# A change to a kernel

A Trainium2 kernel in raw Bass. Each change is traced through the code before it is run; then its result is given, and at the end why.

## The inputs

The reference program's inputs, by name, type and shape:

~~~text
x: float32 [8, 112, 256]
ctx_1024: float32 [8, 375, 256]
g_xattn: float32 [2]
g_ffn: float32 [2]
L0_xattn_Wq: float32 [256, 256]
L0_xattn_Wkv: float32 [256, 512]
L0_xattn_Wp: float32 [256, 256]
L0_xattn_bp: float32 [256]
L0_xattn_ln_g: float32 [16]
L0_xattn_ln_b: float32 [16]
L0_ffn_weight: float32 [256, 256]
L0_ffn_aux_weight1: float32 [256, 256]
L0_ffn_aux_weight2: float32 [256, 256]
L0_ffn_bias: float32 [256]
L1_xattn_Wq1: float32 [256, 512]
L1_xattn_Wk1: float32 [256, 512]
L1_xattn_Wv1: float32 [256, 512]
L1_xattn_Wk2: float32 [256, 512]
L1_xattn_Wv2: float32 [256, 512]
L1_xattn_Wo: float32 [512, 256]
L1_xattn_bo: float32 [256]
L1_ffn_gate_w: float32 [8, 256]
L1_ffn_gate_up_proj: float32 [8, 2048, 256]
L1_ffn_down_proj: float32 [8, 256, 1024]
~~~

## The kernel

This version passes the check below. Parts that the changes do not touch are left out, as marked.

~~~python
import numpy as np
import concourse.bass as bass
from concourse import mybir
from contextlib import ExitStack
F = mybir.dt.float32
FR = mybir.dt.float32r
I32 = mybir.dt.int32
U32 = mybir.dt.uint32
ALU = mybir.AluOpType
ACT = mybir.ActivationFunctionType
AX = mybir.AxisListType
NB, NQ, NC, D = 8, 112, 375, 256
H0, H1 = 16, 8
NT = NB * NQ
NE, NI = 8, 1024
KT1 = [(0, 112), (112, 125), (237, 125), (362, 125)]
KT0 = [(0, 125), (125, 125), (250, 125)]
EPS = 1e-5
class Queue:
    def __init__(self, sem):
        self.sem, self.n, self.items, self.guard = sem, 0, [], []
    def put(self, make, *waits):
        self.n += 1
        self.items.append((make, flat(waits), (self.sem, 1)))
        return (self.sem, self.n)
    def dma(self, count, make, *waits):
        count.n += 16
        self.items.append((make, flat(waits), (count.sem, 16)))
        return (count.sem, count.n)
    def control(self, make):
        self.items.append((make, None, None))
    def issue(self, eng):
        seen = [{}]
        for make, waits, inc in self.items:
            if waits is None:
                make(eng, seen)
                continue
            for sem, value in waits:
                if seen[-1].get(sem.name, 0) < value:
                    eng.wait_ge(sem, value)
                    seen[-1][sem.name] = value
            make(eng).then_inc(*inc)
def f_(ap):
    return ap.bitcast(F)
def matmul3(e, out, a, b, start, stop):
    (ah, al), (bh, bl) = a, b
    e.matmul(out, ah, bh, start=start, stop=False)
    e.matmul(out, ah, bl, start=False, stop=False)
    return e.matmul(out, al, bh, start=False, stop=stop)
class Count:
    def __init__(self, sem):
        self.sem, self.n = sem, 0
def flat(x):
    if x is None:
        return []
    if isinstance(x, list) or (isinstance(x, tuple) and not (len(x) == 2 and isinstance(x[1], int))):
        return [t for y in x for t in flat(y)]
    return [x]
class Ring:
    def __init__(self, slots):
        self.slots, self.idle, self.free = list(slots), list(range(len(slots))), [[] for _ in slots]
    def take(self):
        k = self.idle.pop(0)
        return self.slots[k], self.free[k], k
    def release(self, k, *tokens):
        self.free[k] = flat(tokens)
        self.idle.append(k)
def build(nc, A, out):
    ctx = ExitStack()
    with ctx:
        def sb(name, shape, dt=F):
            return ctx.enter_context(nc.sbuf_tensor(name, shape, dt))
        def sem(name):
            return ctx.enter_context(nc.semaphore(name))
        def overlay(size, *groups):
            made = {}
            for group in groups:
                with ExitStack() as own:
                    for name, n, dt in group:
                        made[name] = own.enter_context(nc.sbuf_tensor(name, [128, n], dt))
            sb(groups[0][0][0] + "_all", [128, size])
            return made
        pe, act, dve, pool, sp = (Queue(sem(n)) for n in ("s_pe", "s_act", "s_dve", "s_pool", "s_sp"))
        ps = ctx.enter_context(nc.psum_tensor("ps", [128, 8, 512], F))
        ident = sb("ident", [128, 128])
        X = sb("X", [NQ, NB, D])
        XN = sb("XN", [NQ, NB, D])
        st = sb("st", [NQ, NB, 6])
        mv = sb("mv", [NQ, NB, 2])
        ve = sb("ve", [NQ, NB])
        rstd = sb("rstd", [NQ, NB])
        mhalf = sb("mhalf", [128, 48])
        gt = sb("gt", [128, 4])
        tg = sb("tg", [128, 4])
        w1n = ("Wq1", "Wk1", "Wv1", "Wk2", "Wv2")
        B = overlay(30720,
# ... lines 97 to 104 left out
        def tile(name, *shape):
            a = B[name][0:shape[0], :]
            if len(shape) == 3:
                a = a.rearrange("p (a b) -> p a b", a=shape[1])
            if len(shape) == 4:
                a = a.rearrange("p (a b c) -> p a b c", a=shape[1], b=shape[2])
            return a
        CT, ZT = tile("CT", 128, 2, 3000), tile("ZT", 128, 1024)
        QM = [tile(f"QM{i}", 128, H0, NQ) for i in range(2)]
# ... lines 114 to 116 left out
        KK = [tile(f"KK{i}", 128, 8, 488) for i in range(2)]
        QL = [tile(f"QL{i}", 128, 2, 8, NQ) for i in range(2)]
        VV = [tile(f"VV{i}", 125, 4, 512) for i in range(2)]
        W1 = {n: tile(n, 128, 2, 512) for n in w1n}
        WO = tile("WO", 128, 4, 256)
        WR, WL = [B[f"WR{i}"] for i in range(3)], [B[f"WL{i}"] for i in range(3)]
        WH = [B[f"WH{i}"] for i in range(2)]
        WS, XGf = overlay(3584, [("WS", 3584, F)], [("XGf", 2048, FR)]).values()
        XTf, XTo = overlay(1792, [("XT", 1792, F)], [("XTo", 1536, FR)]).values()
        XT = XTf[:, :].rearrange("p (a b) -> p a b", a=2)
        def cols(o, a, b):
            return WS[:, o:o + a * b].rearrange("p (a b) -> p a b", a=a)
        Wq0, Wkv, Wp = cols(0, 2, 256), cols(512, 2, 512), cols(1536, 2, 256)
        FW = [cols(2048 + 512 * i, 2, 256) for i in range(3)]
        GW = sb("GW", [128, 2, NE])
# ... lines 132 to 134 left out
        PF = sb("P", [128, 1536])
        P = PF[0:NQ, :].rearrange("p (a b) -> p a b", a=3)
        PT = sb("PT", [128, 8, 448])
# ... lines 138 to 147 left out
        def load(q, make, *waits):
            nsem[0] += 1
            return q.dma(Count(sem(f"s_in{nsem[0]}")), make, *waits)
        l_x = load(sp, lambda e: e.dma_start(X[:, :, :], A["x"].rearrange("b p d -> p b d")))
        l_wq = load(sp, lambda e: e.dma_start(Wq0[:, :, :], A["L0_xattn_Wq"].rearrange("(k p) n -> p k n", p=128)))
# ... lines 153 to 170 left out
        xs = nc.dram_tensor("xs", [NE * NT, D], F).ap()
        ys = nc.dram_tensor("ys", [NE * NT, D], F).ap()
        c_z = dve.put(lambda e: e.memset(ZT, 0.0))
        n_z = Count(sem("s_zero"))
        zeroed = []
        def zero_fill(*waits):
            for dst in (xs, ys):
                dz = dst.rearrange("(p r) d -> p (r d)", p=128)
                for i in range(14):
                    t = sp.dma(n_z, lambda e, i=i, dz=dz: e.dma_start(dz[:, i * 1024:(i + 1) * 1024], ZT), c_z, waits)
            zeroed.append(t)
        c_id0 = pool.put(lambda e: e.memset(ident[:, :], 0.0))
        c_id = pool.put(lambda e: e.affine_select(out=ident[:, :], in_=ident[:, :], compare_op=ALU.not_equal,
                                                  fill=1.0, base=0, pattern=[[-1, 128]], channel_multiplier=1), c_id0)
        c_mh = pool.put(lambda e: e.memset(mhalf[:, :], -0.5))
        c = pool.put(lambda e: e.iota(mi[:, 0:1], pattern=[[0, 1]], base=0, channel_multiplier=1))
        c = dve.put(lambda e: e.tensor_scalar(mi[:, 1:2], mi[:, 0:1], 16, None, ALU.bitwise_and), c)
        c = dve.put(lambda e: e.tensor_copy(mk[:, 0:1], mi[:, 1:2]), c)
# ... lines 189 to 192 left out
        for i in range(2):
            c = pool.put(lambda e, i=i: e.memset(V0[i], 0.0))
            v0h = V0[i].rearrange("p b (h d) -> p (b h) d", d=32)
            c_v1.append(pool.put(lambda e, v0h=v0h: e.memset(v0h[:, :, 16:17], 1.0), c))
            c_kp.append(dve.put(lambda e, i=i: e.tensor_copy(K0[i][:, :, 375:376], ZT[:, 0:8].unsqueeze(2)), c_z))
        c_tg = act.put(lambda e: e.activation(tg[:, :], gt[:, :], ACT.Tanh), l_gx, l_gf)
        c_g4 = dve.put(lambda e: e.tensor_scalar(G4, G, 4.0, None, ALU.mult), l_gb)
        c_b4 = dve.put(lambda e: e.tensor_scalar(B4, Bt, 4.0, None, ALU.mult), l_gb2)
        def center(W, load_tok):
            toks = []
            for k in range(2):
                w = W[:, k, 0:256].rearrange("p (h d) -> p h d", d=16)
                s, u = S2[:, 0:16], S2[:, 16:32]
                a = dve.put(lambda e, w=w, s=s: e.tensor_reduce(s, w, AX.X, ALU.add), load_tok, toks)
                b = dve.put(lambda e, s=s, u=u: e.tensor_scalar(u, s, 1.0 / 16, None, ALU.mult), a, toks)
                c = dve.put(lambda e, w=w, u=u: e.tensor_tensor(
                    w, w, u.unsqueeze(2).to_broadcast([128, 16, 16]), ALU.subtract), b)
                toks = [c]
            return toks
# ... lines 212 to 216 left out
        def later(fn):
            pending.append(fn)
        def run_pending():
            now, pending[:] = pending[:], []
            for fn in now:
                fn()
        def norm_stats(b, *waits):
            a = dve.put(lambda e: e.bn_stats(st[:, b, :], X[:, b, :]), waits)
            a = dve.put(lambda e: e.bn_aggr(mv[:, b, :], st[:, b, :]), a, waits)
            a = pool.put(lambda e: e.tensor_scalar(ve[:, b:b + 1], mv[:, b, 1:2], EPS, None, ALU.add), a)
            rsw[b] = pool.put(lambda e: e.tensor_tensor(rstd[:, b:b + 1], ve[:, b:b + 1], mhalf[0:NQ, 0:1], ALU.pow),
                              a, c_mh)
        def norm_apply(b):
            xnw[b] = dve.put(lambda e: e.tensor_scalar(XN[:, b, :], X[:, b, :], mv[:, b, 0:1], rstd[:, b:b + 1],
                                                       ALU.subtract, ALU.mult), rsw[b], xnr.get(b))
# ... lines 232 to 238 left out
            def copied():
                c = act.put(lambda e: e.activation(XT[:, :, b * NQ:(b + 1) * NQ],
                                                   ps[:, bk, 0:2 * NQ].rearrange("p (k n) -> p k n", k=2), ACT.Copy),
                            t, xtr.get(b))
                misc.release(r, c)
                xtw[b] = c
# ... lines 245 to 248 left out
        def head_norm(get, n, g, be_, store):
            st_ = {}
            def products():
# ... lines 252 to 254 left out
                def squares():
# ... lines 256 to 258 left out
                    def stats():
                        b = dve.put(lambda e: e.tensor_reduce(
                            ss[0:n, i, :], sq[0:n, i, :].rearrange("p (h d) -> p h d", d=16), AX.X, ALU.add), a, fr)
                        d = pool.put(lambda e: e.tensor_scalar(sv[0:n, i, :], ss[0:n, i, :], 1.0 / 16, EPS,
                                                               ALU.mult, ALU.add), b, fr)
                        d = pool.put(lambda e: e.tensor_tensor(sr[0:n, i, :], sv[0:n, i, :], mhalf[0:n, 0:16],
                                                               ALU.pow), d, c_mh)
                        st_["sq"] = (i, ri, k, rk, b, c, d)
                    later(stats)
                later(squares)
            def scaled():
                i, ri, k, rk, b, c, d = st_["sq"]
                v = kn[0:n, k, :].rearrange("p (h d) -> p h d", d=16)
                a = dve.put(lambda e: e.tensor_tensor(
                    v, v, sr[0:n, i, :].unsqueeze(2).to_broadcast([n, 16, 16]), ALU.mult), c, d)
                sqq.release(ri, a, b)
                a = pool.put(lambda e: e.tensor_tensor(kn[0:n, k, :], kn[0:n, k, :], g[0:n, :], ALU.mult),
                             a, l_gb, c_g4)
                a = pool.put(lambda e: e.tensor_tensor(kn[0:n, k, :], kn[0:n, k, :], be_[0:n, :], ALU.add),
                             a, l_gb2, c_b4)
                st_["kn"] = (k, rk, a)
            def parts():
# ... lines 281 to 283 left out
                if g is G:
                    o = KHL[0:n, s, :, :].rearrange("p g (r v d) -> p g r v d", r=2, v=2)
                    hi, lo = o[:, :, :, 0, :], o[:, :, :, 1, :]
                else:
                    o = KHL[0:n, s, :, :].rearrange("p g (v r d) -> p g v r d", r=2, v=2)
                    hi, lo = o[:, :, 0, :, :], o[:, :, 1, :, :]
                a = act.put(lambda e: e.activation(hi.bitcast(FR), x, ACT.Copy), a, hfr)
                def low():
                    c = dve.put(lambda e: e.tensor_tensor(lo, x, hi, ALU.subtract), a, hfr)
                    knq.release(rk, a, c)
                    store([a, c], s, rs)
# ... lines 295 to 297 left out
        def at(step, fn):
            events.setdefault(step, []).append(fn)
        def kv_plan(b):
            buf = b % 2
            qk[b], vv[b] = [], []
            lct = l_ct[0 if b < 1 else 1]
            hl = {}
            def key_products(j):
                off = b * NC + j * 125
                bk, fr, r = misc.take()
                for k in range(2):
                    t = pe.put(lambda e, k=k: e.matmul(ps[0:125, bk, 0:256], CT[:, k, off:off + 125],
                                                       Wkv[:, k, 0:256], start=(k == 0), stop=(k == 1)),
                               lct, w_kv, fr)
                return bk, r, t
            def query_products():
                bk, fr, r = misc.take()
                for k in range(2):
                    t = pe.put(lambda e, k=k: e.matmul(ps[0:NQ, bk, 0:256], XT[:, k, b * NQ:(b + 1) * NQ],
                                                       Wq0[:, k, :], start=(k == 0), stop=(k == 1)),
                               xtw[b], w_q, fr)
                xtr[b] = t
                return bk, r, t
            def values(j):
# ... lines 322 to 327 left out
                def copied():
                    v = act.put(lambda e: e.activation(
                        V0[buf][:, j, :].rearrange("p (h d) -> p h d", d=32)[:, :, 0:16],
                        ps[0:125, bk, 0:256].rearrange("p (h d) -> p h d", d=16), ACT.Copy),
                        t, c_v1, vfree[b - 2] if b > 1 else None)
                    misc.release(r, v)
                    vv[b].append(v)
                later(copied)
            def spread(j, c):
                tok, s, rs = hl[j]
                m = NQ if j is None else 125
                bk, fr, r = misc.take()
                for g in range(4):
# ... lines 341 to 346 left out
                def copied():
# ... lines 348 to 351 left out
                        def second():
                            w.append(dve.put(lambda e: e.tensor_scalar(
                                qv[:, 4 * c:4 * c + 4, 1, :], src, mk[:, 1:2], None, ALU.mult), t, c_mk, w, free_))
                            misc.release(r, w)
                            qk[b].extend(w)
# ... lines 357 to 359 left out
                    if c == 0:
                        w = act.put(lambda e: e.activation(o, src, ACT.Copy), t, free_)
                    else:
                        w = dve.put(lambda e: e.tensor_copy(o, src), t, free_)
                    misc.release(r, w)
# ... lines 365 to 367 left out
            for j, when in ((0, -8), (1, -4), (None, 0), (2, 4)):
                get = query_products if j is None else (lambda j=j: key_products(j))
                n, g, be_ = (NQ, G4, B4) if j is None else (125, G, Bt)
                steps = head_norm(get, n, g, be_, lambda tok, s, rs, j=j: hl.update({j: (tok, s, rs)}))
                for fn, d in zip(steps, (0, 5, 7)):
# ... lines 373 to 378 left out
            for j, when in enumerate((5, 8, 13)):
                at(base + when, lambda j=j: values(j))
        def kv1_gen(b, over):
            n, buf = NB + b, b % 2
            kf = [sfree[n - 2], over]
            qk[n], vv[n] = [], []
            xb = XT[:, :, b * NQ:(b + 1) * NQ]
            if b < 2:
                qk[n].append(dve.put(lambda e: e.tensor_copy(KK[buf][:, :, 487:488], mhalf[:, 0:8].unsqueeze(2)),
                                     kf, c_mh))
            for f in range(4):
# ... lines 390 to 398 left out
                def copied(f=f, bk=bk, r=r, t=t):
                    half_ = [(slice(64 * i, 64 * i + 64), slice(64 - 64 * i, 128 - 64 * i)) for i in range(2)]
                    a = [act.put(lambda e, i=i, hi=hi: e.activation(
                        KK[buf][hi, 2 * f + i, 0:487], ps[hi, bk, 0:487], ACT.Copy), t, kf)
                        for i, (hi, lo) in enumerate(half_)]
                    c = [dve.put(lambda e, i=i, hi=hi, lo=lo: e.tensor_tensor(
                        KK[buf][lo, 2 * f + i, 0:487], ps[hi, bk, 0:487], f_(KK[buf][hi, 2 * f + i, 0:487]),
                        ALU.subtract), a[i], kf) for i, (hi, lo) in enumerate(half_)]
                    qk[n].extend(a + c)
                    misc.release(r, c)
# ... lines 409 to 411 left out
            for f in range(4):
                for k in range(2):
                    t = pe.put(lambda e, k=k, f=f, bk=bk: e.matmul(
                        ps[:, bk, f * NQ:(f + 1) * NQ], W1["Wq1"][:, k, f * 128:(f + 1) * 128], xb[:, k, :],
                        start=(k == 0), stop=(k == 1)), fr, l_w1["Wq1"], xtw[b])
            qf = [kf, vfree[n - 2]] if b == 0 else kf
            def q_copied(bk=bk, r=r, t=t):
                for i in range(2):
# ... lines 420 to 432 left out
            yield
            vf = [vfree[n - 2], over, zeroed]
            for j in range(4):
                bk, fr, r = misc.take()
                rows = NQ if j == 0 else 125
                for k in range(2):
                    if j == 0:
# ... lines 440 to 442 left out
                        xtr[b] = t
                    else:
                        off = b * NC + (j - 1) * 125
                        t = pe.put(lambda e, k=k, bk=bk, off=off: e.matmul(
                            ps[0:125, bk, :], CT[:, k, off:off + 125], W1["Wv2"][:, k, :],
                            start=(k == 0), stop=(k == 1)), fr, l_w1["Wv2"], l_ct)
                def v_copied(j=j, bk=bk, r=r, t=t, rows=rows):
                    c = act.put(lambda e: e.activation(VV[buf][0:rows, j, :], ps[0:rows, bk, :], ACT.Copy), t, vf)
                    misc.release(r, c)
                    vv[n].append(c)
                later(v_copied)
                yield
        SR, TR = Ring([0, 1]), Ring([2, 3])
        PR, PTR = Ring([0, 1, 2]), Ring(range(8))
        MR = Ring([0, 1, 2])
# ... lines 458 to 460 left out
        HA = S2[:, 2048:2496].rearrange("p (i c n) -> p i c n", i=2, c=2)
        HB = S2[:, 2496:2944].rearrange("p (i c n) -> p i c n", i=2, c=2)
        def shape_of(n):
            return (0, n, H0, KT0, 4, NC) if n < NB else (1, n - NB, H1, KT1, 2, NQ + NC)
        def stage_s(n, h):
            layer, b, heads, kts, group, nk = shape_of(n)
            buf = b % 2
            bk, fr, r = SR.take()
            if layer == 0:
                t = pe.put(lambda e: e.matmul(ps[0:NQ, bk, 0:376], QM[buf][:, h, :], K0[buf][:, h // 2, :],
                                              start=True, stop=True), fr, qk[n], c_kp)
            else:
                for v in range(2):
                    t = pe.put(lambda e, v=v: e.matmul(ps[0:NQ, bk, 0:488], QL[buf][:, v, h, :], KK[buf][:, h, :],
# ... lines 475 to 481 left out
            if layer == 0:
                a = act.put(lambda e: e.activation(P[:, p, 0:nk], ps[0:NQ, bk, 0:nk], ACT.Exp,
                                                   bias=nm[:, m:m + 1]), a, pfr)
            else:
                a = act.put(lambda e: e.activation(P[:, p, 0:nk], ps[0:NQ, bk, 0:nk], ACT.Exp,
                                                   bias=nm[:, m:m + 1], accum_out=rsum[:, buf, h:h + 1]),
# ... lines 488 to 491 left out
        def stage_t(n, h):
# ... lines 493 to 501 left out
            if h % 2 == 0 or (layer == 0 and h % 4 != 1):
                c = act.put(lambda e: e.activation(PT[0:125, s, 0:w], ps[0:125, bk, 0:w], ACT.Copy), t, pfr)
            else:
                c = dve.put(lambda e: e.tensor_copy(PT[0:125, s, 0:w], ps[0:125, bk, 0:w]), t, pfr)
            TR.release(r, c)
            info[("t", n, h)] = (c, s, sr_)
        def stage_v(n, h0):
            layer, b, heads, kts, group, nk = shape_of(n)
            buf = b % 2
            if layer == 0:
                for j, (o, w) in enumerate(kts):
                    for i in range(group):
                        h = h0 + i
                        c, s, sr_ = info[("t", n, h)]
                        t = pe.put(lambda e, j=j, i=i, s=s, h=h: e.matmul(
                            ps[32 * i:32 * i + 32, 4, (h // 4) * NQ:(h // 4) * NQ + NQ],
                            V0[buf][:, j, h * 32:h * 32 + 32], PT[0:125, s, j * NQ:(j + 1) * NQ],
                            start=(j == 0), stop=(j == 2), tile_position=(0, 32 * i)), c, obfree[0], vv[n])
            else:
                for i in range(group):
                    h = h0 + i
# ... lines 523 to 534 left out
        def residual(b, bk, bi, gi, t, r, tanh=False):
# ... lines 536 to 539 left out
            def added(a=a):
                a = dve.put(lambda e: e.scalar_tensor_tensor(X[:, b, :], tt[:, i, :], tg[0:NQ, gi:gi + 1],
                                                             X[:, b, :], ALU.mult, ALU.add), a, c_tg, xnw[b])
                ttf[i] = a
                norm_stats(b, a)
            def tanhed():
                c = act.put(lambda e: e.activation(tt[:, i, :], tt[:, i, :], ACT.Tanh), a)
                later(lambda: added(c))
            if tanh:
                later(tanhed)
            else:
                added()
        def tail_gen(n, t):
            layer, b, heads, kts, group, nk = shape_of(n)
            yield
            if layer == 0:
# ... lines 556 to 570 left out
                misc.release(r, a)
            else:
                a = dve.put(lambda e: e.reciprocal(rd[:, 0:8], rsum[:, b % 2, :]), info[("p", n, 7)][0], awt[0])
                a = dve.put(lambda e: e.tensor_tensor(
# ... lines 575 to 580 left out
            yield
            nt = 2 if layer == 0 else 4
            bk2, fr, r = misc.take()
            for i in range(nt):
# ... lines 585 to 591 left out
            bk3, fr, r = misc.take()
            W, lw, bi, gi = (Wp, l_wp, 0, 0) if layer == 0 else (WO, l_wo, 2, 1)
            for i in range(nt):
                t = pe.put(lambda e, i=i: e.matmul(ps[0:NQ, bk3, 0:256], aT[:, i * NQ:(i + 1) * NQ], W[:, i, :],
# ... lines 596 to 599 left out
            yield
            for _ in range(2 if layer == 0 else 0):
                yield
            norm_apply(b)
# ... lines 604 to 613 left out
            for stage, dst, free_ in ((0, HA[:, i], haf), (1, HB[:, i], hbf)):
# ... lines 615 to 624 left out
                if stage == 0:
                    xtr[b] = t
                else:
                    haf[i] = t
                cur, src = c, dst
# ... lines 630 to 639 left out
            yield
            for _ in range(2 if layer == 0 else 0):
                yield
            norm_apply(b)
            yield
            transposed(b)
        R = {n: sb("r_" + n, [NQ, NB, NE]) for n in ("p", "e1", "o1", "e2", "o2", "p2", "m", "t", "u")}
        r1 = {n: sb("q_" + n, [NQ, NB]) for n in ("mx", "z", "v1", "v2", "a", "b", "w1", "w2", "s1", "s2", "d")}
        i1, i2 = sb("i1", [NQ, NB], U32), sb("i2", [NQ, NB], U32)
        cnt = sb("cnt", [NQ, NE], I32)
        dec = sb("dec", [NQ, NE])
        ebase = sb("ebase", [NQ, NE])
        base_ = sb("base", [NQ, 2, NE])
        ebi = sb("ebi", [NQ, 2, NE], I32)
        tri, ones = sq[0:NQ, 0, 0:NQ], sq[0:NQ, 1, 0:NQ]
        n_sc = Count(sem("s_scatter"))
        con, base_tok, scattered, w_toks = {}, [None], [None], []
        V = lambda f, *w: dve.put(f, *w)
        def router_constants():
            c1 = pool.put(lambda e: e.iota(ebi[:, 0, :], pattern=[[NT, NE]], base=0, channel_multiplier=0))
            c2 = pool.put(lambda e: e.iota(ebi[:, 1, :], pattern=[[-1, NE]], base=NE, channel_multiplier=0))
            c1 = pool.put(lambda e: e.tensor_copy(ebase[:, :], ebi[:, 0, :]), c1)
            con["dec"] = pool.put(lambda e: e.tensor_copy(dec[:, :], ebi[:, 1, :]), c2)
            base_tok[0] = pool.put(lambda e: e.tensor_copy(base_[:, 0, :], ebase[:, :]), c1)
            con["ones"] = c3 = pool.put(lambda e: e.memset(ones[:, :], 1.0), qk[NB - 1])
            con["tri"] = pool.put(lambda e: e.affine_select(out=tri[:, :], in_=ones[:, :], compare_op=ALU.is_ge,
                                                            fill=0.0, base=-1, pattern=[[1, NQ]],
                                                            channel_multiplier=-1), c3)
        def route(b):
            r = {n: R[n][:, b, :] for n in R}
            q = {n: r1[n][:, b:b + 1] for n in r1}
            bk, fr, rr = misc.take()
            for k in range(2):
                t = pe.put(lambda e, k=k: e.matmul(ps[0:NQ, bk, 0:8], XT[:, k, b * NQ:(b + 1) * NQ], GW[:, k, :],
                                                   start=(k == 0), stop=(k == 1)), xtw[b], l_gw, fr)
            yield
            a = V(lambda e: e.tensor_reduce(q["mx"], ps[0:NQ, bk, 0:8], AX.X, ALU.max), t)
            a = V(lambda e: e.tensor_scalar(r["t"], ps[0:NQ, bk, 0:8], q["mx"], None, ALU.subtract), a)
            misc.release(rr, a)
            a = act.put(lambda e: e.activation(r["u"], r["t"], ACT.Exp), a)
            yield
            a = V(lambda e: e.tensor_reduce(q["z"], r["u"], AX.X, ALU.add), a)
            a = V(lambda e: e.reciprocal(q["d"], q["z"]), a)
            a = V(lambda e: e.tensor_scalar(r["p"], r["u"], q["d"], None, ALU.mult), a)
            def first_of(src, v, eq, mx, oh, a):
                a = V(lambda e: e.tensor_reduce(v, src, AX.X, ALU.max), a)
                a = V(lambda e: e.scalar_tensor_tensor(eq, src, v, dec[:, :], ALU.is_equal, ALU.mult), a, con["dec"])
                a = V(lambda e: e.tensor_reduce(mx, eq, AX.X, ALU.max), a)
                return V(lambda e: e.tensor_scalar(oh, eq, mx, None, ALU.is_equal), a)
            a = first_of(r["p"], q["v1"], r["e1"], q["a"], r["o1"], a)
            a = V(lambda e: e.scalar_tensor_tensor(r["p2"], r["o1"], -2.0, r["p"], ALU.mult, ALU.add), a)
            yield
            a = first_of(r["p2"], q["v2"], r["e2"], q["b"], r["o2"], a)
            m_tok = V(lambda e: e.tensor_tensor(r["m"], r["o1"], r["o2"], ALU.add), a)
            yield
            bk2, fr, rr2 = misc.take()
            pe.put(lambda e: e.matmul(ps[0:NQ, bk2, 0:8], tri[:, :], r["m"], start=True, stop=True),
                   m_tok, con["tri"], fr)
            t = pe.put(lambda e: e.matmul(ps[0:NQ, bk2, 8:16], ones[:, :], r["m"], start=True, stop=True),
                       con["ones"])
            a = V(lambda e: e.tensor_tensor(q["s1"], q["v1"], q["v2"], ALU.add), m_tok)
            a = V(lambda e: e.reciprocal(q["s2"], q["s1"]), a)
            V(lambda e: e.tensor_tensor(q["w1"], q["v1"], q["s2"], ALU.mult), a)
            w_toks.append(V(lambda e: e.tensor_tensor(q["w2"], q["v2"], q["s2"], ALU.mult), a))
            yield
            i, j = b % 2, 1 - b % 2
            a = V(lambda e: e.tensor_tensor(r["u"], ps[0:NQ, bk2, 0:8], base_[:, i, :], ALU.add), t, base_tok[0])
            c = V(lambda e: e.tensor_tensor(base_[:, j, :], ps[0:NQ, bk2, 8:16], base_[:, i, :], ALU.add),
                  t, base_tok[0], a)
            misc.release(rr2, c)
            base_tok[0] = c
            slots = []
            for oh, s_, i_ in ((r["o1"], q["a"], i1), (r["o2"], q["b"], i2)):
                a = V(lambda e, oh=oh: e.tensor_tensor(r["t"], r["u"], oh, ALU.mult), a)
                a = V(lambda e, s_=s_: e.tensor_reduce(s_, r["t"], AX.X, ALU.add), a)
                a = V(lambda e, s_=s_, i_=i_: e.tensor_copy(i_[:, b:b + 1], s_), a)
                slots.append(a)
            for i_, tok in zip((i1, i2), slots):
                scattered[0] = pool.dma(n_sc, lambda e, i_=i_: e.indirect_dma_start(
                    xs, bass.IndirectOffsetOnAxis(ap=i_[:, b:b + 1], axis=0), XN[:, b, :], None),
                    tok, xnw[b], zeroed)
        lag_t, lag_v = 2, 4
        items = [(n, h) for n in range(2 * NB) for h in range(shape_of(n)[2])]
        first = {n: items.index((n, 0)) for n in range(2 * NB)}
        for b in range(NB):
            kv_plan(b)
        at(first[1] + 1, lambda: zero_fill(qk[1]))
        for b in range(NB):
            g, base = [None], first[NB + b - 1]
            def begin(b=b, g=g):
                g[0] = kv1_gen(b, qk[NB - 1] if b < 2 else [])
            def more(g=g):
                next(g[0], None)
            whens = (0, 2, 4, 5, 7, 9, 10, 12, 14) if b == 0 else (0, 1, 2, 3, 4, 4, 5, 6, 7)
            at(base + whens[0], begin)
            for w in whens:
                at(base + w, more)
        at(first[NB] + 1, router_constants)
        pre_free = []
        at(first[2 * NB - 1], lambda: pre_free.append((pe.sem, pe.n)))
        tails = []
        for s in range(min(events), len(items) + lag_v + 1):
            run_pending()
            if 0 <= s < len(items):
                stage_s(*items[s])
            if 0 <= s - lag_t < len(items):
                stage_t(*items[s - lag_t])
            if 0 <= s - lag_v < len(items):
                n2, h2 = items[s - lag_v]
                group = shape_of(n2)[4]
                if h2 % group == group - 1:
                    g = stage_v(n2, h2 - group + 1)
                    if g is not None:
                        next(g)
                        tails.append(g)
            for g in list(tails):
                if next(g, 0) == 0:
                    tails.remove(g)
            for fn in events.get(s, ()):
                fn()
        big_free = [vfree[2 * NB - 1]]
        wfree_ = {i: pre_free if i < 5 else big_free for i in range(6)}
        while tails or pending:
            run_pending()
            for g in list(tails):
                if next(g, 0) == 0:
                    tails.remove(g)
        big_free = [(pe.sem, pe.n)]
        wfree_[5] = big_free
        xt3 = list(xtw.values())
        ln3 = list(xnw.values())
        w_sem = [Count(sem(f"s_wg{i}")) for i in range(9)]
        wraw, wl = {}, {}
        wread = {}
        def load_expert(e_):
            i = e_ % 3
            for c, (o, n, src) in enumerate(((0, 2048, A["gupT"][e_, :, 0:2048]), (2048, 2048, A["gupT"][e_, :, 2048:4096]),
                                             (4096, 2048, A["dwnT"][e_]))):
                wraw[(e_, c)] = sp.dma(w_sem[3 * i + c], lambda e, o=o, n=n, src=src: e.dma_start(WR[i][:, o:o + n], src),
                                       wfree_[min(3 * e_ + c, 5)] if e_ < 2 else big_free, wread.get(e_ - 3))
        def split_piece(e_, c, first_=False):
            cs = slice(c * 1024, (c + 1) * 1024)
            w, l, h = WR[e_ % 3][:, cs], WL[e_ % 3][:, cs], WH[e_ % 2][:, cs]
            a = act.put(lambda e: e.activation(h, w, ACT.Copy), wraw[(e_, c // 2)], wread.get(e_ - 2))
            q = pool if c % 2 and not first_ else dve
            b = q.put(lambda e: e.tensor_tensor(l, w, f_(h), ALU.subtract), a)
            wl.setdefault(e_, {})[c] = b
        load_expert(0)
        load_expert(1)
        load_expert(2)
        n_tok = V(lambda e: e.tensor_tensor(cnt[:, :], base_[:, 0, :], ebase[:, :], ALU.subtract), base_tok[0])
        sct = scattered[0]
        n_xg = [Count(sem(f"s_xg{i}")) for i in range(5)]
        n_y = [Count(sem(f"s_y{i}")) for i in range(4)]
        begun = [(dve.sem, dve.n), (act.sem, act.n)]
        PTf = PT[:, :, :].rearrange("p a b -> p (a b)")
        HS = PTf[:, 0:1024]
        SG, H32 = (PTf[:, o:o + 1024].rearrange("p (a b) -> p a b", a=2) for o in (1024, 2048))
        HT = HTf[:, 0:3072].rearrange("p (j v n) -> p j v n", j=3, v=2)
        HTo = (HTf[:, 3072:4096], XTo[:, 0:1024])
        XGT = XGf[:, :].rearrange("p (j v n) -> p j v n", j=2, v=2)
        XGTo = XTo[:, 1024:1536].rearrange("p (v n) -> p v n", v=2)
        YS = cols(2048, 4, 256)
        XG = PF[:, 0:1280].rearrange("p (a b) -> p a b", a=5)
        pairs, slots_h = Ring([(0, 1), (2, 3), (4, 7)]), Ring([0, 1, 2])
        halves = Ring([0, 1])
        ybank = [list(begun), list(begun)]
        for ring in (pairs, slots_h, halves):
            ring.free = [list(begun) for _ in ring.free]
        xgfree, xtf, ysf, tl, unit = {}, {}, {}, {}, {}
        def tile_load(row, xi):
            return sp.dma(n_xg[xi], lambda e: e.dma_start(XG[:, xi, :], xs[row:row + 128, :]),
                          sct, xgfree.get(xi), big_free)
        def load_pair(e_):
            tl[e_] = [tile_load(e_ * NT + t_ * 128, 2 * (e_ % 2) + t_) for t_ in range(2)]
        def x_in(e_):
            j = e_ % 2
            (bk, _), fr, r = pairs.take()
            for t_ in range(2):
                for k in range(2):
                    t = pe.put(lambda e, k=k, t_=t_: e.transpose(
                        ps[:, bk, k * 256 + t_ * 128:k * 256 + t_ * 128 + 128],
                        XG[:, 2 * j + t_, k * 128:(k + 1) * 128], ident[:, :]), tl[e_], fr)
                xgfree[2 * j + t_] = t
            a = act.put(lambda e: e.activation(XGT[:, j, 0, :], ps[:, bk, :], ACT.Copy), t, xtf.get(j), begun)
            c = dve.put(lambda e: e.tensor_tensor(XGT[:, j, 1, :], ps[:, bk, :], f_(XGT[:, j, 0, :]), ALU.subtract),
                        a, xtf.get(j))
            pairs.release(r, c)
            tl[("x", e_)] = [a, c]
        def up(e_, dc):
            j = e_ % 2
            banks, fr, r = pairs.take()
            for part_ in range(2):
                for c2 in range(2):
                    for k in range(2):
                        o = k * 2048 + part_ * 1024 + (2 * dc + c2) * 128
                        t = pe.put(lambda e, k=k, o=o, part_=part_, c2=c2: matmul3(
                            e, ps[:, banks[part_], c2 * 256:(c2 + 1) * 256],
                            [WH[e_ % 2][:, o:o + 128], WL[e_ % 3][:, o:o + 128]],
                            [XGT[:, j, v, k * 256:(k + 1) * 256] for v in range(2)], k == 0, k == 1),
                            tl[("x", e_)], fr, wl[e_][o // 1024])
                if part_ == 0:
                    tgate = t
            if dc == 3:
                xtf[j] = t
            i, hfr, rh = halves.take()
            s_ = act.put(lambda e: e.activation(SG[:, i, :], ps[:, banks[0], :], ACT.Silu), tgate, hfr)
            m = dve.put(lambda e: e.tensor_tensor(H32[:, i, :], SG[:, i, :], ps[:, banks[1], :], ALU.mult),
                        s_, t, hfr)
            pairs.release(r, s_, m)
            unit[(e_, dc)] = (i, rh, m)
        def up_split(e_, dc):
            i, rh, m = unit[(e_, dc)]
            s_, fr, r = slots_h.take()
            a = act.put(lambda e: e.activation(HT[:, s_, 0, :], H32[:, i, :], ACT.Copy), m, fr)
            c = dve.put(lambda e: e.tensor_tensor(HT[:, s_, 1, :], H32[:, i, :], f_(HT[:, s_, 0, :]), ALU.subtract),
                        a, fr)
            halves.release(rh, a, c)
            unit[(e_, dc)] = (s_, r, [a, c])
        def down(e_, dc):
            s_, r, toks = unit[(e_, dc)]
            last = []
            for t_ in range(2):
                for c2 in range(2):
                    o, w = c2 * 256 + t_ * 128, 4096 + (2 * dc + c2) * 256
                    t = pe.put(lambda e, t_=t_, c2=c2, o=o, w=w: matmul3(
                        e, ps[:, 5 + t_, 0:256], [HT[:, s_, v, o:o + 128] for v in range(2)],
                        [WH[e_ % 2][:, w:w + 256], WL[e_ % 3][:, w:w + 256]],
                        dc == 0 and c2 == 0, dc == 3 and c2 == 1), toks, ybank[t_], wl[e_][4 + dc // 2])
                last.append(t)
            slots_h.release(r, t)
            if dc == 3:
                for t_ in range(2):
                    y_out(last[t_], 5 + t_, 2 * (e_ % 2) + t_, e_ * NT + t_ * 128)
        def y_out(t, bk, i, row):
            if i % 2:
                c = act.put(lambda e: e.activation(YS[:, i, :], ps[:, bk, 0:256], ACT.Copy), t, ysf.get(i))
            else:
                c = dve.put(lambda e: e.tensor_copy(YS[:, i, :], ps[:, bk, 0:256]), t, ysf.get(i))
            ybank[bk - 5] = [c]
            ysf[i] = sp.dma(n_y[i], lambda e: e.dma_start(ys[row:row + 128, :], YS[:, i, :]), c)
        def extra_tile(e_, t_):
            row = e_ * NT + t_ * 128
            l = tile_load(row, 4)
            for k in range(2):
                t = pe.put(lambda e, k=k: e.transpose(ps[:, 5, k * 128:(k + 1) * 128],
                                                      XG[:, 4, k * 128:(k + 1) * 128], ident[:, :]), l, ybank[0],
                           (act.sem, act.n), (dve.sem, dve.n))
            xgfree[4] = t
            a = act.put(lambda e: e.activation(XGTo[:, 0, :], ps[:, 5, 0:256], ACT.Copy), t)
            c = dve.put(lambda e: e.tensor_tensor(XGTo[:, 1, :], ps[:, 5, 0:256], f_(XGTo[:, 0, :]), ALU.subtract), a)
            hs = []
            for q in range(2):
                for part_ in range(2):
                    bk = 2 * q + part_
                    for k in range(2):
                        o = k * 2048 + part_ * 1024 + q * 512
                        t = pe.put(lambda e, k=k, o=o, bk=bk: matmul3(
                            e, ps[:, bk, :], [XGTo[:, v, k * 128:(k + 1) * 128] for v in range(2)],
                            [WH[e_ % 2][:, o:o + 512], WL[e_ % 3][:, o:o + 512]], k == 0, k == 1), c, a)
                s_ = act.put(lambda e, q=q: e.activation(SG[:, q, :], ps[:, 2 * q, :], ACT.Silu), t)
                hs.append(dve.put(lambda e, q=q: e.tensor_tensor(
                    HS[:, q * 512:(q + 1) * 512], SG[:, q, :], ps[:, 2 * q + 1, :], ALU.mult), s_, t))
            cs = []
            for q, bk in ((0, 4), (1, 7)):
                for k in range(4):
                    kk = 4 * q + k
                    t = pe.put(lambda e, kk=kk, k=k, bk=bk: e.transpose(
                        ps[:, bk, k * 128:(k + 1) * 128], HS[:, kk * 128:(kk + 1) * 128], ident[:, :]), hs[q])
                o = slice(q * 512, (q + 1) * 512)
                a = act.put(lambda e, o=o, bk=bk: e.activation(HTo[0][:, o], ps[:, bk, :], ACT.Copy), t)
                c = dve.put(lambda e, o=o, bk=bk: e.tensor_tensor(HTo[1][:, o], ps[:, bk, :], f_(HTo[0][:, o]),
                                                                  ALU.subtract), a)
                cs.append([a, c])
            for k in range(8):
                t = pe.put(lambda e, k=k: matmul3(
                    e, ps[:, 6, 0:256], [HTo[v][:, k * 128:(k + 1) * 128] for v in range(2)],
                    [WH[e_ % 2][:, 4096 + k * 256:4352 + k * 256], WL[e_ % 3][:, 4096 + k * 256:4352 + k * 256]],
                    k == 0, k == 7), cs[k // 4], ybank[1])
            y_out(t, 6, 2 * (e_ % 2) + 1, row)
        engines = (pe, act, dve, sp)
        def skip_unless(count_above, e_, body):
            counts = [c for c in n_xg + n_y]
            before = [(q, q.n) for q in engines] + [(c, c.n) for c in counts]
            for q in engines:
                def begin(eng, seen, q=q):
                    if seen[-1].get(n_tok[0].name, 0) < n_tok[1]:
                        eng.wait_ge(*n_tok)
                        seen[-1][n_tok[0].name] = n_tok[1]
                    v = eng.value_load(cnt[0:1, e_:e_ + 1], min_val=0, max_val=NT)
                    g = ExitStack()
                    g.enter_context(eng.If(v > count_above))
                    q.guard.append(g)
                    seen.append(dict(seen[-1]))
                q.control(begin)
            body()
            delta = [(c, n, c.n) for c, n in before]
            for q in engines:
                own = [(q, dict_n(before, q), q.n)]
                if q is sp:
                    own += [d for d in delta if d[0] in counts]
                def end(eng, seen, q=q, own=own):
                    q.guard.pop().close()
                    seen.pop()
                    with eng.Else():
                        for c, a_, b_ in own:
                            if b_ > a_:
                                eng.wait_ge(c.sem, a_)
                                eng.sem_inc(c.sem, b_ - a_)
                q.control(end)
        def dict_n(before, q):
            return [n for c, n in before if c is q][0]
        def overflow(e_, t_):
            def body():
                extra_tile(e_, t_)
                if t_ < 6:
                    overflow(e_, t_ + 1)
            skip_unless(128 * t_, e_, body)
        def all_over():
            toks = [(q.sem, q.n) for q in (pe, act, dve)]
            for ring in (pairs, slots_h, halves):
                for f in ring.free:
                    f += toks
            for k in (0, 1):
                ybank[k] = ybank[k] + toks
        load_pair(0)
        load_pair(1)
        for c in range(6):
            split_piece(0, c, True)
        x_in(0)
        units = [(e_, dc) for e_ in range(NE) for dc in range(4)]
        for i in range(len(units) + 2):
            if i < len(units):
                e_, dc = units[i]
                up(e_, dc)
                if dc == 2 and e_ + 1 < NE:
                    x_in(e_ + 1)
                    if e_ + 2 < NE:
                        load_pair(e_ + 2)
            if 1 <= i <= len(units):
                up_split(*units[i - 1])
            if i >= 2:
                p_, pdc = units[i - 2]
                down(p_, pdc)
                if pdc == 3:
                    overflow(p_, 2)
                    all_over()
                    wread[p_] = (pe.sem, pe.n)
                    if p_ + 3 < NE:
                        load_expert(p_ + 3)
            if i < len(units) and dc >= 1 and e_ + 1 < NE:
                split_piece(e_ + 1, 2 * dc - 2)
                split_piece(e_ + 1, 2 * dc - 1)
        ylast = list(ysf.values())
        n_g = [Count(sem(f"s_g{i}")) for i in range(4)]
        n_o = Count(sem("s_out"))
        yfree = {}
        ot = None
        Y2 = XT.rearrange('p a b -> p (a b)')[:, 0:1024].rearrange('p (a b) -> p a b', a=4)
        OUT = X
        for b in range(NB):
            g = []
            for c_, i_ in enumerate((i1, i2)):
                s_ = (2 * b + c_) % 4
                g.append(pool.dma(n_g[s_], lambda e, b=b, s_=s_, i_=i_: e.indirect_dma_start(
                    Y2[0:NQ, s_, :], None, ys, bass.IndirectOffsetOnAxis(ap=i_[:, b:b + 1], axis=0)),
                    ylast, yfree.get(s_)))
            s0, s1 = (2 * b) % 4, (2 * b + 1) % 4
            i = b % 2
            a = V(lambda e, b=b, i=i, s0=s0: e.tensor_scalar(tt[:, i, :], Y2[0:NQ, s0, :], r1["w1"][:, b:b + 1], None,
                                                             ALU.mult), g[0], w_toks, yfree.get("t%d" % i),
                  ttf[i])
            a = V(lambda e, b=b, i=i, s1=s1: e.scalar_tensor_tensor(
                tt[:, i, :], Y2[0:NQ, s1, :], r1["w2"][:, b:b + 1], tt[:, i, :], ALU.mult, ALU.add), a, g[1])
            yfree[s0] = yfree[s1] = a
            a = V(lambda e, b=b, i=i: e.scalar_tensor_tensor(X[:, b, :], tt[:, i, :], tg[0:NQ, 3:4], X[:, b, :],
                                                             ALU.mult, ALU.add), a)
            yfree["t%d" % i] = a
            ot = sp.dma(n_o, lambda e, b=b: e.dma_start(out[b, :, :], X[:, b, :]), a)
        sp.control(lambda eng, seen: eng.wait_ge(*ot))
        sp.control(lambda eng, seen: [eng.wait_ge(*y) for y in ylast])
        block = ctx.enter_context(nc.Block())
        block.sync(lambda e: sp.issue(e))
        block.gpsimd(lambda e: pool.issue(e))
        block.scalar(lambda e: act.issue(e))
        block.vector(lambda e: dve.issue(e))
        block.tensor(lambda e: pe.issue(e))
def kernel(**inputs):
    import concourse.bacc as _bacc
    from concourse.bass_utils import run_bass_kernel_spmd as _run
    a = {k: np.asarray(v) for k, v in inputs.items()}
    host = {n: a[n] for n in a if n not in ("ctx_1024", "L0_xattn_ln_g", "L0_xattn_ln_b", "L1_ffn_gate_w",
                                            "L1_ffn_gate_up_proj", "L1_ffn_down_proj")}
    host["ctxT"] = a["ctx_1024"].reshape(NB * NC, D).T
    host["lng16"] = np.tile(a["L0_xattn_ln_g"], 16)
    host["lnb16"] = np.tile(a["L0_xattn_ln_b"], 16)
    host["gate_wT"] = a["L1_ffn_gate_w"].T
    host["gupT"] = a["L1_ffn_gate_up_proj"].reshape(NE, 2 * NI, 2, 128).transpose(0, 3, 2, 1).reshape(NE, 128, 4096)
    host["dwnT"] = a["L1_ffn_down_proj"].reshape(NE, D, 8, 128).transpose(0, 3, 2, 1).reshape(NE, 128, 2048)
    nc = _bacc.Bacc("TRN2", target_bir_lowering=False, num_devices=1)
    arrays, args = {}, {}
    for name, v in host.items():
        v = np.ascontiguousarray(v)
        arrays[f"in_{name}"] = v
        args[name] = nc.dram_tensor(f"in_{name}", v.shape, mybir.dt.from_np(v.dtype), kind="ExternalInput").ap()
    out = nc.dram_tensor("out_0", (NB, NQ, D), F, kind="ExternalOutput").ap()
    build(nc, args, out)
    r = _run(nc, [arrays], core_ids=[0])
    return r.results[0]["out_0"]
~~~

## The check

Each version is built for the chip and then run in the instruction-level simulator with its race detector on. The run must end, and the outputs must be finite and agree with the reference within bounds. A version can fail by a data race, a semaphore race, a deadlock, NaN or inf, wrong values, a read of memory that it has not written, or a refusal by the build. The simulator fills memory that was never written with NaN and refuses most reads of bytes that still belong to an earlier tile.

## Change 1, to the kernel above

~~~diff
--- before.py
+++ after.py
@@ -771,10 +771,12 @@
         w_sem = [Count(sem(f"s_wg{i}")) for i in range(9)]
         wraw, wl = {}, {}
         wread = {}
-        def load_expert(e_):
+        def load_expert(e_, chunks=(0, 1, 2)):
             i = e_ % 3
             for c, (o, n, src) in enumerate(((0, 2048, A["gupT"][e_, :, 0:2048]), (2048, 2048, A["gupT"][e_, :, 2048:4096]),
                                              (4096, 2048, A["dwnT"][e_]))):
+                if c not in chunks:
+                    continue
                 wraw[(e_, c)] = sp.dma(w_sem[3 * i + c], lambda e, o=o, n=n, src=src: e.dma_start(WR[i][:, o:o + n], src),
                                        wfree_[min(3 * e_ + c, 5)] if e_ < 2 else big_free, wread.get(e_ - 3))
         def split_piece(e_, c, first_=False):
@@ -785,8 +787,7 @@
             b = q.put(lambda e: e.tensor_tensor(l, w, f_(h), ALU.subtract), a)
             wl.setdefault(e_, {})[c] = b
         load_expert(0)
-        load_expert(1)
-        load_expert(2)
+        load_expert(1, (0, 1))
         n_tok = V(lambda e: e.tensor_tensor(cnt[:, :], base_[:, 0, :], ebase[:, :], ALU.subtract), base_tok[0])
         sct = scattered[0]
         n_xg = [Count(sem(f"s_xg{i}")) for i in range(5)]
@@ -826,6 +827,8 @@
                         a, xtf.get(j))
             pairs.release(r, c)
             tl[("x", e_)] = [a, c]
+            tl[("over", e_)] = xgl = tile_load(e_ * NT + 256, 4)
+            xgfree[4] = xgl
         def up(e_, dc):
             j = e_ % 2
             banks, fr, r = pairs.take()
@@ -880,12 +883,12 @@
             ysf[i] = sp.dma(n_y[i], lambda e: e.dma_start(ys[row:row + 128, :], YS[:, i, :]), c)
         def extra_tile(e_, t_):
             row = e_ * NT + t_ * 128
-            l = tile_load(row, 4)
+            l = tl[("over", e_)] if t_ == 2 else tile_load(row, 4)
             for k in range(2):
                 t = pe.put(lambda e, k=k: e.transpose(ps[:, 5, k * 128:(k + 1) * 128],
                                                       XG[:, 4, k * 128:(k + 1) * 128], ident[:, :]), l, ybank[0],
                            (act.sem, act.n), (dve.sem, dve.n))
-            xgfree[4] = t
+            xgfree[4] = [t, l]
             a = act.put(lambda e: e.activation(XGTo[:, 0, :], ps[:, 5, 0:256], ACT.Copy), t)
             c = dve.put(lambda e: e.tensor_tensor(XGTo[:, 1, :], ps[:, 5, 0:256], f_(XGTo[:, 0, :]), ALU.subtract), a)
             hs = []
@@ -962,8 +965,11 @@
                     f += toks
             for k in (0, 1):
                 ybank[k] = ybank[k] + toks
+        act.put(lambda e: e.activation(ve[:, 0:1], mhalf[0:NQ, 0:1], ACT.Silu), (pool.sem, pool.n))
         load_pair(0)
         load_pair(1)
+        load_expert(1, (2,))
+        load_expert(2)
         for c in range(6):
             split_piece(0, c, True)
         x_in(0)
~~~

### Trace

1. The diff, in order.
- `load_expert` gains `chunks`; it touches WR slots and `w_sem`.
- The startup loads become expert 0 in full and expert 1 chunks 0 and 1.
- `x_in` gains `tile_load(e_ * NT + 256, 4)`, writing XG slot 4 and counting on `n_xg[4]`; it sets `xgfree[4] = xgl`.
- `extra_tile` uses `tl[("over", e_)]` when `t_ == 2`, and sets `xgfree[4] = [t, l]`.
- An ACT Silu reads `mhalf` and writes `ve[:, 0:1]`. The rest of experts 1 and 2 is loaded after `load_pair(1)`.

2. Is any expert load lost or misordered? `load_expert(0)` gives chunks 0-2 with frees 0, 1, 2. `load_expert(1, (0, 1))` uses `wfree_[3]` and `wfree_[4]`. The later `(2,)` uses `wfree_[min(5,5)]`, which is `big_free`. Expert 2 uses `big_free`. Each chunk has its own `w_sem[3 * i + c]`, so moving issue positions changes no expected value: all are 16. `split_piece(0, ...)` needs only expert 0, and `split_piece(1, ...)` is first called in loop trip 1, after every load is queued. `wread.get(e_ - 3)` is None for these. This hunk is closed.

3. Is the Silu legal and ordered? Its input is `mhalf[0:NQ, 0:1]`, memset by pool (`c_mh`). Its output is `ve`, whose printed writer and reader are both pool, in `norm_stats`. The wait `(pool.sem, pool.n)` covers every pool put so far. Pool DMAs count elsewhere and do not touch `ve`. Input and output are fp32 SBUF on ScalarE. Nothing reads this result, and later pool work in `split_piece` does not touch `ve`. Closed by that wait.

4. Is the first early load of slot 4 safe? `x_in(0)` reads rows 256 to 383 of `xs` into PF columns 1024 to 1279. `zero_fill` covers 14 × 1024 × 128 elements, which equals 7168 × 256, so all of `xs` is written. Scatters wait for `zeroed`, and the load waits for `sct`. The highest row is 7 × 896 + 383 = 6655, below 7168. The columns were the third P slot; `big_free` is the final PE count after the attention tails, which is past the transposes that read P. Parts of `stage_s` and `stage_t` are left out, so only the printed P accesses are covered. The load's token is `n_xg[4]` = 16.

5. When does slot 4 get its next writer? The main loop runs `up`, then at `dc == 2` calls `x_in(e_ + 1)`.
- Trip i = 2: unit (0, 2), so `x_in(1)` issues the load of rows 1152 to 1279 into slot 4. Its wait is `xgfree[4] = xgl`, the previous load at 16. Its own token is 32.
- Trip i = 5: `units[3]` = (0, 3), so `down(0, 3)` runs and then `overflow(0, 2)`.
- Trip i = 6: `x_in(2)` loads again.

The slot is therefore handed to expert 1 three trips before expert 0's overflow body uses it.

6. Does anything make the second load wait for expert 0's transposes? The free token names only completion of the first DMA, not a reader. The readers are these: `e.transpose(... XG[:, 4, k * 128:(k + 1) * 128], ident[:, :])`, with waits `l, ybank[0], (act.sem, act.n), (dve.sem, dve.n)`. For expert 0, `l` is `n_xg[4]` at 16. The load of expert 1 finishes at 32, and no wait on the PE stream up to these transposes asks for 32. ACT and DVE tokens come from `up`, `up_split`, `split_piece` and `y_out`, none of which waits on `n_xg[4]`. The PE read and DMA write of PF columns 1024 to 1279 are unordered. The Trainium skill on DMA names the full completion semaphore as the ordering a kernel author has, and that semaphore value is not awaited here.

7. Could the SP queue close the gap through its guard? `skip_unless` makes SP wait for `n_tok`, load a count and enter its own branch. When the body is skipped, Else executes `eng.wait_ge(c.sem, a_)` with `a_` = 32, but that is on SP, only in the untaken case. PE enters its own `If` without an SP token. In the taken branch PE goes straight to the transposes. The gap stays open.

8. Does the value come out right even if the DMA happened to land first? The slot would hold rows 1152 onward, expert 1's rows. `extra_tile(0, 2)` would then process them with expert 0's weights and write them to `ys` row 256. So the likely timing also gives wrong contents. The same happens for a middle expert: for e = 3, `x_in(4)` is at trip i = 14 and `overflow(3, 2)` at i = 17. Only e = 7 escapes, since there is no `x_in(8)`.

9. Is the read reached? The condition is `v > 128 * 2`. Each of 896 tokens picks two experts, so 1792 assignments fall on 8 experts, a mean of 224. One of experts 0 to 6 above 256 suffices, a small imbalance of the router. The inputs are not printed, so this is probable and not certain. If no count passes 256, the faulty read never executes.

10. Do the counts stay consistent otherwise? Building expert 0's nested bodies t = 3..6 adds four loads, 64, taking `n_xg[4]` from 32 to 96. In the skipped case SP waits for 32 and adds 64. `x_in(2)` then waits for `xgfree[4] = [t, l]` with l = 96, which both paths reach. There is no deadlock. The transposes' wait for 16 is met by the first load alone, because the second load is issued only after 16.

11. Weighing: the expert load move and the Silu close. The single slot 4 is rewritten by `x_in(e_ + 1)` before `extra_tile(e_, 2)` reads it, with no order between DMA write and PE read. The detector should report this before any output comparison; wrong values rank second. The remaining chance of a pass is that no expert from 0 to 6 exceeds 256 rows. The forecast is a data race on XG slot 4.

Verdict before the run: it fails with a data race (chance of passing: 8 in 100).

### Result

The version failed with a data race.

~~~text
RaceCondition: Single-core race (core 0)
READ(P) without proper synchronization with prior op WRITE(P) that updates s_xg4 to 352, but this READ only waited on s_xg4 >= 272. The prior op is SDMA packets on HWDGE queue of SP (qSPDynamicHW) engines 0,1,2,3,4,5,6,7,8,9,10,11,12,13,14,15 (#90 on engine 0).
Prior Instruction I-599 :  SP DMACopy wait:S[s_xg4]>=336 out=[dt.float32@P_set+1024:[[1536, 128], [1, 256]]] in=[dt.float32@xs_set+1212416:[[256, 128], [1, 256]]] queue=qSPDynamicHW mode=Copy oob_is_err=True cce_op=AluOpType.bypass single_packet=False ant_dge_precooked=True  update:S[s_xg4]+=16
Current Instruction I-13301 :  PE Matmult wait:S[s_act]>=900 out=[dt.float32@ps_set+2560:[[4096, 128], [1, 128]]] in=[dt.float32@ident_set:[[128, 128], [1, 128]], dt.float32@P_set+1024:[[1536, 128], [1, 128]]] start_tensor_calc=True stop_tensor_calc=True is_transpose=True tile_size=(128, 128) tile_position=(0, 0)  update:S[s_pe]++1
~~~

## Trying a fix

Steps 5 and 6 found this. `I-599` is the SP load of expert 5 from row 4736, counting `s_xg4` from 336 to 352; `I-13301` is expert 4's PE transpose of the same `P` columns into bank 5, whose load token is 272.

~~~diff
--- before.py
+++ after.py
@@ -828,4 +828,5 @@
             pairs.release(r, c)
             tl[("x", e_)] = [a, c]
+        def load_over(e_):
             tl[("over", e_)] = xgl = tile_load(e_ * NT + 256, 4)
             xgfree[4] = xgl
@@ -974,4 +975,5 @@
             split_piece(0, c, True)
         x_in(0)
+        load_over(0)
         units = [(e_, dc) for e_ in range(NE) for dc in range(4)]
         for i in range(len(units) + 2):
@@ -991,4 +993,6 @@
                     overflow(p_, 2)
                     all_over()
+                    if p_ + 1 < NE:
+                        load_over(p_ + 1)
                     wread[p_] = (pe.sem, pe.n)
                     if p_ + 3 < NE:
~~~

The load for expert e + 1 now follows `overflow(e, 2)` in the SP stream and waits for `[t, l]`, the last body's transpose and load, which the Else paths also reach. Expert 4's token becomes 336, and no later load is in flight while its bodies run. SP now waits for PE before each such load, yet everything PE needs up to there was queued earlier, so a deadlock is unlikely. A second hidden fault, in the Silu or moved loads, is the smaller risk. Chance of passing: 88 in 100.

The patched version passed the check.

The run confirms that the read of slot 4 and the later loads are now ordered; the patched version was not run on a chip. The patch cures the fault. It gives up issuing expert e + 1's load before `overflow(e, 2)`, yet that load is still queued four trips ahead of its own overflow body. The Silu and the moved expert loads passed with it, and no run tested them alone.

## Why change 1 failed

A completion wait on the previous DMA does not order the readers of the tile that it loaded; a new write into the slot must also come after the last reader of the old tile. The message reports the same missing order from the other side, as a read that did not wait for the newer write. Waiting there for 352 would end the race but feed expert 5's rows to expert 4's body; the order owed is the load's wait for PE's transposes.

Before the change `extra_tile` queued its own load, and `xgfree[4] = t` named the transpose. A chip would be harmed too: the next expert's rows could pass through this expert's weights.

The trace in hindsight. The forecast was right. Step 6 decided it: the load's free token names no reader of the tile still waiting in slot 4. Steps 5 and 8 placed the load three trips early, and the message's pair of experts is the same pattern. Step 6 leaves `x_in` out of its sources of ACT and DVE tokens, but those puts follow loads into slots 0 to 3.

The result settles step 9's doubt: PE entered expert 4's body, so its count exceeded 256. Step 4 rested partly on left-out lines. In the patched version the next expert's load is queued only after all the bodies of this one.

To carry over. When a load into a single-slot buffer is moved ahead of its use, check that the next load into that slot is ordered after the last reader of the previous tile, directly or through other waits, and not only after the previous load. In a builder like this one, where `put` hands out the reader's token, the load must be queued after that reader for its wait to name it.
